# A change to a kernel

A Trainium2 kernel in raw Bass. Each change is traced through the code before it is run; then its result is given, and at the end why.

## The inputs

The reference program's inputs, by name, type and shape:

~~~text
L0_attn_x: float32 [8, 2048, 512]
L0_attn_A: float32 [64, 64]
L0_attn_dt_A: float32 []
L0_attn_B_w: float32 [64, 512]
L0_attn_B_b: float32 [64]
L0_attn_C_w: float32 [64, 512]
L0_attn_C_b: float32 [64]
L0_attn_D_w: float32 [512, 64]
L0_attn_D_b: float32 [512]
L0_attn_conv_w: float32 [512, 1, 3]
L0_attn_conv_b: float32 [512]
L0_attn_gate_w: float32 [1024, 512]
L0_attn_gate_b: float32 [1024]
L0_attn_ln_in_g: float32 [512]
L0_attn_ln_in_b: float32 [512]
L0_attn_ln_st_g: float32 [64]
L0_attn_ln_st_b: float32 [64]
L0_ffn_W: float32 [512, 512]
L0_ffn_b: float32 [512]
L0_ffn_V_r: float32 [512, 32]
L0_ffn_C: float32 [512, 32]
~~~

## The kernel

This version passes the check below. Parts that the changes do not touch are left out, as marked.

~~~python
# ... lines 1 to 3 stand in the diff
from concourse import mybir
ALU = mybir.AluOpType
ACT = mybir.ActivationFunctionType
F32 = mybir.dt.float32
I32 = mybir.dt.int32
AX_X = mybir.AxisListType.X
P = 128
B = 8
T = 2048
H = 512
S = 64
R = 32
KH = H // P
CT = 64
NC = T // CT
TOK = B * CT
NJ = TOK // P
BJ = B // NJ
EPS = 1e-5
SQUARINGS = 18
WIDE = S + 1
TERMS = 12
NQ = 4
QT = CT // NQ
PAIRS = CT // 2
CR, CE, CD, CM, CM2, SLOT = 0, 1, 2, 2 + S, 2 + 2 * S, 2 + 3 * S
OUT = [f"out{j}" for j in range(NJ)]
D_IN = [f"d_in{q}" for q in range(NQ)]
# ... lines 32 to 38 left out
M_USERS = [("ffn", m, "F", "abca"[m]) for m in range(KH)] + [("conv", k, "A", "de"[k % 2]) for k in range(KH)] \
# ... lines 40 to 42 left out
PE_FFN = (1, 2, 4, 5) + tuple(range(6, 18))
PE_W = range(9, 13)
PE_X = (18, 18, 21, 21)
PE_SSM = (19, 20, 22, 23)
PE_IG = range(24, 40)
PE_O = range(30, 46)
PE_B = range(40, 44)
PE_GATE = range(44, 60)
PE_D = (46, 50, 54, 58)
# ... lines 52 to 55 left out
V_XG = (29, 30, 33, 34, 37, 38, 41, 42)
# ... lines 57 to 64 stand in the diff
PE_W_LAST = (42, 43, 53)
PE_SSM_LAST = (48, 50, 57)
PE_O_LAST = (52, 54, 61)
# ... lines 68 to 83 stand in the diff
            return ctx.enter_context(nc.sbuf_tensor(name, shape, dt))
        def sem(name):
            return ctx.enter_context(nc.semaphore(name))
        ident = sb("ident", [P, P])
        gateT = sb("gateT", [P, KH, 2 * H])
        WT = sb("WT", [P, KH, H])
        BT = sb("BT", [P, KH, P])
# ... lines 91 to 97 left out
        dbias = sb("dbias", [P, 1])
# ... lines 99 to 102 left out
        AC = sb("AC", [S, S])
        MT = sb("MT", [S, S])
        Dcat = sb("Dcat", [P, 3 * S])
        Mscan = sb("Mscan", [P, 2, 2 * S])
        vT = sb("vT", [S, B])
        st_b_wide = sb("st_b_wide", [S, P])
        xa = sb("xa", [P, NJ, H])
        xc = sb("xc", [P, NJ, H])
        stats = sb("stats", [P, NJ, 2, 6])
# ... lines 112 to 118 stand in the diff
        xnT = sb("xnT", [P, KH, TOK])
        xnorm = [sb(f"xnorm{p}", [P, KH, TOK]) for p in range(2)]
        xg = sb("xg", [P, KH, TOK])
        G = [sb(f"G{p}", [P, KH, TOK]) for p in range(2)]
        cT = [sb(f"cT{p}", [S, TOK]) for p in range(2)]
        dT = sb("dT", [P, TOK])
        dtok = sb("dtok", [P, NQ, 3 * S])
        dw = sb("dw", [32, CT, SLOT])
        wtok = sb("wtok", [P, NQ, CD + S])
        wr = sb("wr", [P, NQ, P])
        ys = sb("ys", [P, TOK])
# ... lines 130 to 135 stand in the diff
        q = sb("q", [B, 1])
        banks = [ctx.enter_context(nc.psum_tensor(f"bank{n}", [P, TOK], F32)) for n in range(8)]
        scanP = banks[0]
        tbank = {}
        for n, (what, k, _) in enumerate(T_USERS):
            tbank[what, k] = banks[1 + n % 2]
        mbank = {(what, k): banks[{"a": 3, "b": 4, "c": 7, "d": 5, "e": 6}[bank]] for what, k, _, bank in M_USERS}
        cbank = [mbank["conv", k] for k in range(KH)]
# ... lines 144 to 150 stand in the diff
            ffn_mm silu_done gate_mm gates_done g_done
# ... lines 152 to 180 left out
        def wait_for(eng, name, per, n, k):
            v = n * per + k
            if isinstance(v, int) and v <= 0:
                return
            eng.wait_ge(s[name], v)
# ... lines 186 to 194 stand in the diff
            n = [u[:2] for u in users].index((what, k))
# ... lines 196 to 221 left out
        def _(sp):
# ... lines 223 to 234 left out
            sp.wait_ge(s["dve_cleared"], 1)
            sp.dma_start(BT[:, :, 0:S], by_rows(BT_d)).then_inc(s["bt_in"], 16)
            sp.dma_start(WT[:], by_rows(WT_d)).then_inc(s["weights_in"], 16)
            sp.dma_start(gateT[:], by_rows(gateT_d)).then_inc(s["gate_in"], 16)
# ... lines 239 to 246 stand in the diff
                hold(sp)
                wait_for(sp, "w_ready", CT, c, 2 if q == NQ - 1 else QT * (q + 1) + 2 - CT)
                sp.dma_start(dw[0:B, QT * q:QT * q + QT, CD:SLOT],
                             dtok[:, q, :]).then_inc(s[D_IN[q]], 16)
# ... lines 251 to 322 left out
        def _(pool):
# ... lines 324 to 327 left out
            nc.gpsimd.memset(dw[0:B, :, CE:CE + 1], (S * EPS) ** 0.5).then_inc(s["pool_cleared"], 1)
            pool.wait_ge(s["dve_cleared"], 1)
            def step(i, t):
                wait_for(pool, "q_ready", CT, i, t + 1)
# ... lines 332 to 352 stand in the diff
                col = lambda a, j: a[:, j:j + 1]
                half_power = lambda a, b, j: g.tensor_tensor(col(b, j), col(a, j), minus_half[:, j:j + 1], ALU.pow)
                first = [
                    lambda: g.tensor_scalar(nm, m0, scale[0], None, ALU.mult),
                    lambda: g.tensor_scalar(both, var, scale[1] * (1.0 + EPS), EPS * EPS, ALU.mult, ALU.add),
# ... lines 358 to 366 stand in the diff
                    lambda: half_power(both, rr, 0),
# ... lines 368 to 375 left out
                    lambda: g.tensor_tensor(bx, nm, r1, ALU.mult),
# ... lines 377 to 383 stand in the diff
                    if "F" in parts:
# ... lines 385 to 394 left out
            iteration(NC - 1, "FC")
# ... lines 396 to 407 stand in the diff
                    wait_for(act, "zfill", KH, c + 1, KH)
                for j in tiles:
                    a_(z[:, j, :], xa[:, j, :], ACT.Identity, bias=ln[:, 5, j:j + 1],
                       scale=ln[:, 2, j:j + 1]).then_inc(s["xn_done"], 1)
# ... lines 412 to 425 left out
            def make_y(c, k):
                wait_for(act, "zfill", KH, c + 1, k + 1)
                wait_for(act, "xnorm_done", KH, c - 1, k + 1)
                a_(y[:, k, :, 1:CT + 1], tbank["z", k][:].rearrange("p (b t) -> p b t", b=B),
                   ACT.Identity, bias=v_("ln_b", k), scale=v_("ln_g", k)).then_inc(s["y_done"], 1)
# ... lines 431 to 435 left out
            def centre_tap(c, k):
                wait_for(act, "y_done", KH, c + 1, k + 1)
                if k == 0:
                    wait_for(act, "xg_done", KH, c, 0)
                elif k == 1:
                    wait_for(act, "dT_done", 1, c, 0)
                else:
                    wait_for(act, "xnorm_done", KH, c, k - 1)
                a_(cbank[k][:].rearrange("p (b t) -> p b t", b=B), y[:, k, :, 1:CT + 1],
                   ACT.Identity, bias=v_("conv_b", k), scale=v_("conv_w1", k)).then_inc(s["t1_done"], 1)
            def copy_xnT(c, k):
                wait_for(act, "xfill", KH, c, k + 1)
                wait_for(act, "ffn_mm", KH, c, 0)
                nc.scalar.copy(xnT[:, k, :], tbank["x", k][:]).then_inc(s["xnT_done"], 1)
            def input_gate(c, m):
                wait_for(act, "ig_mm", KH, c, m + 1)
                bank = mbank["ig", m] if c else ibank[m]
                a_(bank[:], bank[:], ACT.Tanh, scale=0.5,
                   bias=v_("in_gate_b", m)).then_inc(s["igs_done"], 1)
            def copy_c(c, p):
                wait_for(act, "c_mm", 1, c, 1)
                wait_for(act, "ys_done", 1, c - 1, 0)
                a_(cT[p][:], mbank["c", 0][0:S, :], ACT.Identity, bias=sm("C_b"), scale=0.5).then_inc(s["cT_done"], 1)
            def copy_dT(c):
                wait_for(act, "b_mm", 1, c, 1)
# ... lines 461 to 466 stand in the diff
                    wait_for(act, D_IN[q], 16, c, 0)
                nc.scalar.copy(dtok[:, 2 * h:2 * h + 2, :],
                               tbank["d", h][:, 0:6 * S].rearrange("p (q e) -> p q e", q=2)
                               ).then_inc(s["dtok_done"], 1)
# ... lines 471 to 493 left out
            for b in range(B // 2):
                p0 = CT * (b % BJ)
                act.dma_start(xa[p0:p0 + CT, b // BJ, :], x[b, 0:CT, :]).then_inc(s["xa_in"], 16)
# ... lines 497 to 504 stand in the diff
                a_(halo[:, k, :, 1:2 * NC + 1], hbank[k][:].rearrange("p (b m) -> p b m", b=B), ACT.Identity,
                   bias=v_("ln_b", k), scale=v_("ln_g", k)).then_inc(s["y_done"], 1)
            def first_taps(c):
                for k in range(2):
                    make_y(c, k)
                for k in range(2):
                    centre_tap(c, k)
# ... lines 512 to 536 stand in the diff
# ... lines 537 to 558 left out
# ... lines 559 to 564 stand in the diff
# ... lines 565 to 591 left out
            for q in range(NQ):
# ... lines 593 to 595 left out
                a_(wr[:, q, 0:S], wtok[:, q, CD:CD + S], ACT.Copy,
                   scale=wtok[:, q, CR:CR + 1]).then_inc(s["last_wr"], 1)
                wait_for(act, "last_wT", 1, q, 1)
                bank = last_w[q][0:S, 0:P]
                a_(bank, bank, ACT.Identity, bias=sm("st_b"), scale=sm("st_g")).then_inc(s["last_sn"], 1)
        @block.vector
# ... lines 602 to 610 stand in the diff
# ... lines 611 to 618 left out
            V.memset(st_b_wide[:], 1.0).then_inc(s["dve_cleared"], 1)
            for k in range(KH):
# ... lines 621 to 638 stand in the diff
            TH, HH = TOK // 2, H // 2
# ... lines 640 to 648 left out
            def right_tap(c, k, h, p):
                wait_for(dve, "conv_half", 2 * KH, c, 2 * k + h + 1)
                rows = slice(B // 2 * h, B // 2 * (h + 1))
                bank = cbank[k][:, TH * h:TH * (h + 1)].rearrange("p (b t) -> p b t", b=B // 2)
                ins = V.scalar_tensor_tensor(out=xnorm[p][:, k, TH * h:TH * (h + 1)].rearrange("p (b t) -> p b t", b=B // 2),
                                             in0=y[:, k, rows, 2:CT + 2], scalar=v_("conv_w2", k), in1=bank,
                                             op0=ALU.mult, op1=ALU.add)
                if h:
                    ins.then_inc(s["xnorm_done"], 1)
# ... lines 658 to 735 left out
            def square_sum(i, t):
                wait_for(dve, "w_ready", CT, i, t + 1)
                w_eps = dw[0:B, t, CE:CD + S]
                V.scalar_tensor_tensor(out=wq[:], in0=w_eps, scalar=1.0 / S, in1=w_eps, op0=ALU.mult, op1=ALU.mult,
                                       accum_out=q[:]).then_inc(s["q_ready"], 1)
# ... lines 741 to 747 stand in the diff
                V.scalar_tensor_tensor(out=dw[0:B, t, CD:CM], in0=dw[0:B, before, CM:CM2], scalar=r,
                                       in1=dw[0:B, t, CD:CM], op0=ALU.mult, op1=ALU.add).then_inc(s["w_ready"], 1)
# ... lines 750 to 781 left out
            def vec_op(k):
                wait_for(dve, "vec_ready", 1, k, 0)
# ... lines 784 to 791 stand in the diff
            link(V.tensor_scalar(pick[:], mask[:], -1.0, 1.0, ALU.mult, ALU.add))
            link(V.tensor_tensor(pick[:], pick[:], sm("inv"), ALU.add))
            link(V.tensor_reduce(absrow[:, 3:4], pick[:], AX_X, ALU.min))
# ... lines 795 to 859 stand in the diff
            link(V.tensor_scalar(Dcat[0:S, S:2 * S], AC[:], sm("st_g"), None, ALU.mult))
            assert done[0] == SETUP_M
            for h in range(2):
                gated_x(0, 2, h, 0)
# ... lines 864 to 883 stand in the diff
                    if A:
                        if t in conv_at:
                            k, part = divmod(conv_at.index(t), 4)
                            if part < 2:
# ... lines 888 to 895 stand in the diff
# ... lines 896 to 921 left out
        def _(pe):
# ... lines 923 to 944 left out
            def fill_o(c, j, m, i, middle):
# ... lines 946 to 948 left out
                ins = tp(tbank["o", j][:, P * m:P * m + P], sgT[:, m, P * j:P * j + P], ident[:])
# ... lines 950 to 958 stand in the diff
                         dT[:, P * q:P * q + P], Dcat[:],
                         start=True, stop=True)
                if q % 2:
                    ins.then_inc(s["dfill"], 1)
            def ffn(c, m, k, i, middle):
# ... lines 964 to 969 stand in the diff
                    ins.then_inc(s["ffn_mm"], 1)
# ... lines 971 to 976 stand in the diff
                    ins.then_inc(s["gate_mm"], 1)
            def in_gate(c, m, k, p, i, middle):
                if c == 0:
                    pe.wait_ge(s["xnorm_done"], k + 1)
                elif k == 0:
                    wait_for(pe, "xnorm_done", KH, c, KH)
                    wait_bank(pe, M_USERS, "ig", m, i, middle)
                ins = mm((mbank["ig", m] if c else ibank[m])[:], gateT[:, k, H + P * m:H + P * m + P], xnorm[p][:, k, :],
                         start=(k == 0), stop=(k == KH - 1))
                if k == KH - 1:
                    ins.then_inc(s["ig_mm"], 1)
            def b_proj(c, k, i, middle):
                if k == 0:
                    wait_bank(pe, M_USERS, "b", 0, i, middle)
                wait_for(pe, "xg_done", KH, c, k + 1)
                ins = mm(mbank["b", 0][:], BT[:, k, :], xg[:, k, :], start=(k == 0), stop=(k == KH - 1))
# ... lines 993 to 999 stand in the diff
                if k == KH - 1:
                    ins.then_inc(s["c_mm"], 1)
# ... lines 1002 to 1047 left out
                ins.then_inc(s["zfill"], 1)
# ... lines 1049 to 1078 stand in the diff
                    pe.wait_ge(s["wprime_done"], KH)
# ... lines 1080 to 1082 left out
                        in_gate(0, *IG0[piece], 0, -1, False)
# ... lines 1084 to 1126 stand in the diff
                        if t in PE_SSM:
                            ssm(i - 1, PE_SSM.index(t), i, middle)
                    if A:
# ... lines 1130 to 1136 stand in the diff
                        gate(i, m, k, p, i, middle)
# ... lines 1138 to 1143 left out
                            last_fill_o(PE_O_LAST.index(t))
# ... lines 1145 to 1156 stand in the diff
            iteration(1, 1, "ASFC", False)
# ... lines 1158 to 1163 left out
            last_fill_o(3)
# ... lines 1165 to 1176 stand in the diff
    a = {k: np.asarray(v) for k, v in inputs.items()}
# ... lines 1178 to 1189 left out
        np.broadcast_to(powers, (S, SQUARINGS)), np.broadcast_to(halves, (S, SQUARINGS))], axis=1)
# ... lines 1191 to 1205 left out
~~~

## The check

Each version is built for the chip and then run in the instruction-level simulator with its race detector on. The run must end, and the outputs must be finite and agree with the reference within bounds. A version can fail by a data race, a semaphore race, a deadlock, NaN or inf, wrong values, a read of memory that it has not written, or a refusal by the build. The simulator fills memory that was never written with NaN and refuses most reads of bytes that still belong to an earlier tile. The race detector takes semaphore waits and drains, with what follows from them, as order. Queue order serves between TensorE's matmuls and transposes, except in the row-tile case below; on another engine it does not order a compute instruction's write after an earlier compute instruction's read, whatever the distance. It also counts as data races, when nothing orders them, two engines on one PSUM bank and 32-partition quadrant, reads included; two matmuls from different row tiles of one tiling mode into one bank and quadrant; and two Pool instructions in which different Q7 cores both read or both write the same 16 partitions, the cores being counted from each operand's start partition. A wait on an engine's compute instruction covers its earlier compute instructions. Most reads of SBUF or PSUM bytes last written under another tensor's name are refused, padding included.

## Change 1, to the kernel above

~~~diff
--- before.py
+++ after.py
@@ -1,3 +1,4 @@
+import math
 from contextlib import ExitStack
 import numpy as np
 import concourse.bass as bass
@@ -57,8 +58,8 @@
 V_ADD = (35, 36, 39, 40, 43, 44, 47, 48)
 V_G = (49, 50, 53, 54, 57, 58, 61, 62)
 POOL_LN = range(34, 46)
-PE_Z_FIRST = (3, 3, 6, 6)
-V_CONV_FIRST = range(7, 23)
+PE_Z_FIRST = (6, 6, 8, 8)
+V_CONV_FIRST = range(9, 25)
 PE_GATE_LAST = (21, 24, 25, 26) + tuple(range(29, 41))
 V_G_LAST = (29, 30, 34, 37, 38, 41, 42, 45)
 LAST = NC - 1
@@ -68,16 +69,28 @@
 V_YS_LAST = (46, 49, 56)
 V_SG_LAST = (50, 51, 52, 53, 59, 60)
 V_ADD_LAST = (54, 55, 57, 58, 62, 63)
-PE_HALO = (0, 1, 2, 3)
-PE_Z0 = (4, 5, 6, 7)
-DVE_WPRIME = (0, 1, 2, 3)
-DVE_CONV = (6, 8, 10, 12)
+PE_FFN_FIRST = range(5, 21)
+PE_C_FIRST = (21, 22, 23, 24)
+PE_X_FIRST = (18, 18, 23, 23)
+PE_IG_FIRST = range(25, 41)
+PE_B_FIRST = (41, 42, 43, 45)
+PE_D_FIRST = (48, 51, 54, 58)
+V_XG_FIRST = (31, 32, 35, 36, 39, 40, 43, 44)
+DIRECT = 8
+PE_BREST0 = (0, 0, 1, 1)
+PE_D0 = (3, 3, 3)
+PE_LOW_RANK = (0, 1)
+PE_HALO = (2, 2, 3, 3)
+PE_Z0 = (4, 4, 5, 5)
+DVE_STATS1 = (0, 0, 1, 1)
+DVE_WPRIME = (2, 3, 3, 4)
+DVE_CONV = (5, 6, 7, 9)
 IG0 = tuple((m, k) for k in range(KH) for m in range(3)) + tuple((3, k) for k in range(KH))
-PE_IG0 = (8, 9, 9, 10, 10, 11, 12, 12, 13, 14, 14, 15, 15, 16, 16, 17)
-PE_X0 = (13, 13, 15, 15)
-DVE_XG0 = (16, 17)
-DVE_STATS2 = (15, 16, 17, 17)
-DVE_VEC = (8, 9, 10, 11)
+PE_IG0 = (6, 7, 8, 8, 9, 10, 11, 11, 12, 13, 14, 14, 15, 16, 16, 17)
+PE_X0 = (10, 10, 12, 12)
+DVE_XG0 = (16, 16)
+DVE_STATS2 = (13, 14, 14, 15)
+SERIES = [1.0 / math.factorial(n) for n in range(TERMS + 1)]
 def build(nc, x, ident_d, gateT_d, WT_d, VT_d, CrT_d, BT_d, CwT_d, DT_d, vec_d, small_d, Bb_d, out):
     with ExitStack() as ctx:
         def sb(name, shape, dt=F32):
@@ -112,7 +125,7 @@
         mv = sb("mv", [P, NJ, 2])
         sums = sb("sums", [P, 2, NJ])
         unused = sb("unused", [P, H])
-        ln = sb("ln", [P, 7, NJ])
+        ln = sb("ln", [P, 9, NJ])
         z = sb("z", [P, NJ, H])
         y = sb("y", [P, KH, B, CT + 2])
         halo = sb("halo", [P, KH, B, 2 * NC + 2])
@@ -130,6 +143,9 @@
         sgT = sb("sgT", [P, KH, TOK])
         VT, CrT = sgT[0:R, 0, :], sgT[0:R, 1, :]
         As, XX = (sgT[0:S, k, 0:2 * S].rearrange("p (a b) -> p a b", a=2) for k in (2, 3))
+        A2 = sgT[0:S, 2, 2 * S:4 * S]
+        Bs = sgT[0:S, 2, 4 * S:7 * S].rearrange("p (a b) -> p a b", a=3)
+        A34 = sgT[0:S, 3, 2 * S:5 * S].rearrange("p (a b) -> p a b", a=3)
         o = sb("o", [P, NJ, H])
         wT = sb("wT", [P, 32 + WIDE])
         wq = sb("wq", [B, S + 1])
@@ -144,7 +160,9 @@
         wbank = [banks[3 + k] for k in range(KH)]
         hbank = [banks[n] for n in (7, 1, 2, 3)]
         ibank = [banks[n] for n in (3, 4, 7, 5)]
+        b0bank = mbank["b", 0]
         names = """held consts vec_ready bt_in gate_in vc_in weights_in halo_in xa_in xc_in dve_cleared pool_cleared pe_setup dve_setup halo_zeroed wprime_mm wprime_done bt_steps
+            hmean_done hvar_done b0_mm dT0_done dfirst_mm dfirst_done q0_mm q0_done
             p_ready r_ready w_ready q_ready wT_ready rest_ready a_ready
             stats_done mv_done mean_done var_done ln_done z_done zfill y_done halo_y t1_done conv_half xnorm_done xn_done xfill xnT_done
             ig_mm igs_done xg_done b_mm dT_done dfill dtok_done c_mm cT_done
@@ -186,9 +204,9 @@
         def wait_ln(eng, n, k):
             if n >= 0:
                 if n < 3:
-                    k = {LN_Z: SETUP_LN_Z, LN_OPS: SETUP_LN}.get(k, k)
-                wait_for(eng, "ln_done", 1, (0, SETUP_LN_Z, SETUP_LN_Z + SETUP_LN)[n] if n < 3
-                         else SETUP_LN_Z + 2 * SETUP_LN + LN_OPS * (n - 3), k)
+                    k = {LN_Z: (HALO_LN, SETUP_LN_Z, SETUP_LN_Z)[n], LN_OPS: (HALO_LN, SETUP_LN, SETUP_LN)[n]}.get(k, k)
+                wait_for(eng, "ln_done", 1, (0, HALO_LN, HALO_LN + SETUP_LN)[n] if n < 3
+                         else HALO_LN + 2 * SETUP_LN + LN_OPS * (n - 3), k)
         def hold(eng):
             eng.sem_inc(s["held"], 1)
         def wait_bank(eng, users, what, k, i, middle):
@@ -239,8 +257,13 @@
             for dst, src in [(CwT[:, :, 0:S], by_rows(CwT_d)), (DT[0:WIDE, :], DT_d)]:
                 sp.dma_start(dst, src).then_inc(s["gate_in"], 16)
             def send_d(c, q):
-                if isinstance(c, int) and c == 0:
+                if c == 0:
                     sp.wait_ge(s["pool_cleared"], 3)
+                    if q == 0:
+                        sp.wait_ge(s["q0_done"], 1)
+                        sp.dma_start(dw[0:B, DIRECT:QT, CD:SLOT],
+                                     dtok[0:B * (QT - DIRECT), 0, :]).then_inc(s[D_IN[0]], 16)
+                        return
                 wait_for(sp, "dtok_done", 2, c, q // 2 + 1)
                 hold(sp)
                 wait_for(sp, W_IN[q], 16, c, 0)
@@ -332,21 +355,24 @@
                 nc.gpsimd.tensor_tensor(dw[0:B, t, CR:CR + 1], q[:], minus_half[0:B, 0:1],
                                         ALU.pow).then_inc(s["r_ready"], 1)
             def ln_op(n, k):
-                if n < 3:
+                nm, a, r1, both, rr, bx, bz, rr0, bz0 = (ln[:, a, :] for a in range(9))
+                if n in (1, 2):
                     m0, scale, var = mv[:, :, 0], (-1.0, 1.0), mv[:, :, 1]
                 else:
                     m0, scale, var = sums[:, 0, :], (None, 1.0 / H), sums[:, 1, :]
-                nm, a, r1, both, rr, bx, bz = (ln[:, a, :] for a in range(7))
-                if n >= 3:
                     nm = m0
+                if n == 0:
+                    rr, bz = rr0, bz0
                 if k == 0:
-                    if n < 3:
-                        wait_for(pool, "mv_done", NJ, n, NJ)
+                    if n == 0:
+                        pool.wait_ge(s["hvar_done"], NJ)
+                    elif n < 3:
+                        wait_for(pool, "mv_done", NJ, n - 1, NJ)
                     else:
                         wait_for(pool, "var_done", NJ, n - 3, NJ)
                     wait_for(pool, "xn_done", NJ, n - 1, 0)
                 wait_ln(pool, n, k)
-                if k == (3 if n < 3 else 2):
+                if n > 1 and k == 2:
                     wait_for(pool, "z_done", NJ, n, 0)
                 hold(pool)
                 g = nc.gpsimd
@@ -358,9 +384,13 @@
                     lambda: g.tensor_scalar(a, var, scale[1], EPS, ALU.mult, ALU.add),
                 ]
                 whole = lambda a, b: g.tensor_tensor(b, a, minus_half[:], ALU.pow)
-                ins = (first + [
+                ins = (first[1:2] + [
                     lambda: whole(both, rr),
                     lambda: g.tensor_tensor(bz, nm, rr, ALU.mult),
+                ] if n == 0 else first[0:2] + [
+                    lambda: whole(both, rr),
+                    lambda: g.tensor_tensor(bz, nm, rr, ALU.mult),
+                    first[2],
                     lambda: whole(a, r1),
                     lambda: g.tensor_tensor(bx, nm, r1, ALU.mult),
                 ] if n < 3 else first[1:] + [
@@ -377,7 +407,7 @@
                 ])[k]()
                 ins.then_inc(s["ln_done"], 1)
             for n in range(3):
-                for k in range(SETUP_LN if n else SETUP_LN_Z):
+                for k in range(SETUP_LN if n else HALO_LN):
                     ln_op(n, k)
             def iteration(i, parts):
                 for t in range(CT):
@@ -396,12 +426,22 @@
         @block.scalar
         def _(act):
             a_ = nc.scalar.activation
-            def normalise_z(n, src=xa, dst=z):
+            def normalise_z(n):
                 wait_ln(act, n, LN_Z)
                 wait_for(act, "xfill", KH, n - 1, 0)
+                src, dst, rr, bz = (xc, o, 7, 8) if n == 0 else (xa, z, 4, 6)
                 for j in range(NJ):
-                    a_(dst[:, j, :], src[:, j, :], ACT.Identity, bias=ln[:, 6, j:j + 1],
-                       scale=ln[:, 4, j:j + 1]).then_inc(s["z_done"], 1)
+                    a_(dst[:, j, :], src[:, j, :], ACT.Identity, bias=ln[:, bz, j:j + 1],
+                       scale=ln[:, rr, j:j + 1]).then_inc(s["z_done"], 1)
+            def halo_sums():
+                act.wait_ge(s["halo_in"], 16 * B)
+                for j in range(NJ):
+                    a_(G[0][:, j, :], xc[:, j, :], ACT.Copy, scale=-1.0 / H,
+                       accum_out=sums[:, 0, j:j + 1]).then_inc(s["hmean_done"], 1)
+                act.wait_ge(s["hmean_done"], NJ)
+                for j in range(NJ):
+                    a_(G[0][:, j, :], xc[:, j, :], ACT.Square, bias=sums[:, 0, j:j + 1],
+                       accum_out=sums[:, 1, j:j + 1]).then_inc(s["hvar_done"], 1)
             def normalise_x(c, tiles):
                 if tiles[0] == 0:
                     wait_ln(act, c + 1, LN_OPS)
@@ -461,6 +501,27 @@
                 a_(dT[:].rearrange("p (q b t) -> p b q t", q=NQ, b=B),
                    mbank["b", 0][:].rearrange("p (b q t) -> p b q t", q=NQ, b=B),
                    ACT.Identity, bias=dbias[:]).then_inc(s["dT_done"], 1)
+            def copy_dT_first():
+                act.wait_ge(s["b0_mm"], 1)
+                a_(dT[:, 0:P].rearrange("p (h b t) -> p b h t", h=2, b=B),
+                   b0bank[:, 0:P].rearrange("p (b h t) -> p b h t", h=2, b=B),
+                   ACT.Identity, bias=dbias[:]).then_inc(s["dT0_done"], 1)
+            def copy_dT_rest():
+                act.wait_ge(s["b_mm"], 1)
+                a_(dT[:, P:].rearrange("p (q b t) -> p b q t", q=NQ - 1, b=B),
+                   b0bank[:, P:].rearrange("p (b q t) -> p b q t", q=NQ - 1, b=B),
+                   ACT.Identity, bias=dbias[:]).then_inc(s["dT_done"], 1)
+            def copy_first_slots(u):
+                act.wait_ge(s["dfirst_mm"], u + 1)
+                nc.scalar.copy(dw[0:B, 2 * u:2 * u + 2, CD:SLOT],
+                               ibank[u][0:B, 0:6 * S].rearrange("p (t e) -> p t e", t=2)
+                               ).then_inc(s["dfirst_done"], 1)
+            def copy_dtok_first():
+                act.wait_ge(s["q0_mm"], 1)
+                nc.scalar.copy(dtok[0:B * (QT - DIRECT), 0, :], tbank["d", 0][0:B * (QT - DIRECT), 0:3 * S]
+                               ).then_inc(s["q0_done"], 1)
+                act.wait_ge(s["dfill"], 1)
+                nc.scalar.copy(dtok[:, 1, :], tbank["d", 0][:, 3 * S:6 * S]).then_inc(s["dtok_done"], 1)
             def copy_dtok(c, h):
                 wait_for(act, "dfill", 2, c, h + 1)
                 for q in range(2 * h, 2 * h + 2):
@@ -497,8 +558,8 @@
             act.wait_ge(s["dve_cleared"], 1)
             a_(xg[0:1, 0, 0:1], ones[0:1, 0:1], ACT.Silu)
             act.wait_ge(s["consts"], 16 * 4)
-            act.wait_ge(s["vec_ready"], VEC_OPS)
-            normalise_z(0, xc, o)
+            halo_sums()
+            normalise_z(0)
             normalise_z(1)
             for k in range(KH):
                 act.wait_ge(s["zfill"], k + 1)
@@ -512,25 +573,27 @@
             act.wait_ge(s["halo_zeroed"], KH)
             act.wait_ge(s["y_done"], KH)
             copy_halo(0)
+            act.wait_ge(s["vec_ready"], VEC_OPS)
             act.wait_ge(s["wprime_done"], KH)
-            for k in range(KH):
+            for k in range(3):
                 make_y(0, k)
                 centre_tap(0, k)
             normalise_x(0, range(NJ))
-            input_gate(0, 0)
-            copy_xnT(0, 0)
-            copy_xnT(0, 1)
-            input_gate(0, 1)
-            input_gate(0, 2)
-            copy_xnT(0, 2)
-            copy_xnT(0, 3)
-            input_gate(0, 3)
+            make_y(0, 3)
+            centre_tap(0, 3)
+            for k in range(KH):
+                copy_xnT(0, k)
+            for m in range(KH):
+                input_gate(0, m)
             act.wait_ge(s["dve_setup"], SETUP_M + 2)
-            copy_dT(0)
-            copy_dtok(0, 0)
+            copy_dT_first()
+            act.wait_ge(s["pool_cleared"], 3)
+            for u in range(DIRECT // 2):
+                copy_first_slots(u)
+            copy_dT_rest()
+            copy_dtok_first()
             copy_dtok(0, 1)
             normalise_z(2)
-            copy_c(0, 0)
             def iteration(i, p, parts):
                 A, F, C = ("A" in parts), ("F" in parts), ("C" in parts)
                 if A:
@@ -559,6 +622,8 @@
                 if A:
                     for k in range(KH):
                         copy_xnT(i + 1, k)
+                    if i == 0:
+                        copy_c(0, 0)
                     if "S" in parts:
                         row_means(i + 3)
                     input_gate(i + 1, 0)
@@ -602,9 +667,11 @@
         def _(dve):
             done = [0]
             def link(ins):
+                mark(ins)
+                dve.wait_ge(s["dve_setup"], done[0])
+            def mark(ins):
                 done[0] += 1
                 ins.then_inc(s["dve_setup"], 1)
-                dve.wait_ge(s["dve_setup"], done[0])
             V = nc.vector
             V.memset(ones[:], 1.0)
             V.memset(wT[:], 0.0)
@@ -621,18 +688,15 @@
                 V.memset(halo[:, k, :, 0:2 * NC + 2:2 * NC + 1], 0.0).then_inc(s["halo_zeroed"], 1)
             dve.wait_ge(s["consts"], 16 * 4)
             dve.wait_ge(s["dve_cleared"], 1)
-            V.memset(ys[S:WIDE, :], 0.5)
-            def half_stats(n, src, j, h):
-                if j == 0 and h == 0:
-                    wait_for(dve, "mv_done", NJ, n, 0)
-                V.bn_stats(stats[:, j, h, :], src[:, j, H // 2 * h:H // 2 * (h + 1)]).then_inc(s["stats_done"], 1)
             def bn_stats(n, j, h):
                 if j == 0 and h == 0:
                     wait_for(dve, "xa_in", 16 * B, n, 0)
-                half_stats(n, xa, j, h)
+                    wait_for(dve, "mv_done", NJ, n - 1, 0)
+                V.bn_stats(stats[:, j, h, :], xa[:, j, H // 2 * h:H // 2 * (h + 1)]).then_inc(s["stats_done"], 1)
             def aggregate(n):
-                wait_for(dve, "stats_done", 2 * NJ, n, 2 * NJ)
-                wait_ln(dve, n - 1, 3)
+                wait_for(dve, "stats_done", 2 * NJ, n - 1, 2 * NJ)
+                if n == 2:
+                    wait_ln(dve, 1, 5)
                 hold(dve)
                 for j in range(NJ):
                     V.bn_aggr(mv[:, j, :], stats[:, j, :, :].rearrange("p h e -> p (h e)")).then_inc(s["mv_done"], 1)
@@ -741,7 +805,9 @@
             def even_step(i, t):
                 before = (t - 1) % CT
                 r = dw[0:B, before, CR:CR + 1]
-                if i == 0 and t == 0:
+                if i == 0 and t < DIRECT:
+                    dve.wait_ge(s["dfirst_done"], t // 2 + 1)
+                if i == 0 and t == DIRECT:
                     wait_for(dve, D_IN[0], 16, i, 16)
                 wait_for(dve, "r_ready", CT, i, t)
                 wait_for(dve, "a_ready", PAIRS, i, t // 2)
@@ -784,8 +850,12 @@
                 vec_ops[k]().then_inc(s["vec_ready"], 1)
             link(V.tensor_scalar(As[:].rearrange("p a b -> p (a b)"), small[:, 0:2 * S], sm("dt"), None, ALU.mult))
             link(V.tensor_reduce(absrow[:, 0:1], As[:, 0, :], AX_X, ALU.add, apply_absolute_value=True))
+            vec_op(0)
+            vec_op(1)
             dve.wait_ge(s["pe_setup"], 1)
             link(V.tensor_reduce(absrow[0:1, 1:2], scanP[0:1, 0:S], AX_X, ALU.max))
+            vec_op(2)
+            vec_op(3)
             dve.wait_ge(s["pe_setup"], 2)
             link(V.tensor_copy(absrow[:, 2:3], scanP[0:S, 0:1]))
             link(V.tensor_scalar(mask[:], sm("pow"), absrow[:, 2:3], None, ALU.is_lt))
@@ -795,65 +865,91 @@
             link(V.tensor_scalar(absrow[:, 4:5], absrow[:, 3:4], 1.0, None, ALU.min))
             link(V.tensor_scalar(As[:].rearrange("p a b -> p (a b)"), As[:].rearrange("p a b -> p (a b)"),
                                  absrow[:, 4:5], None, ALU.mult))
-            link(V.tensor_copy(XX[:, 0, :], ident[0:S, 0:S]))
+            assert done[0] == SETUP_A
+            def horner(a, part, src, c):
+                return V.scalar_tensor_tensor(out=Bs[:, a, :], in0=src, scalar=SERIES[c] / SERIES[4 * a],
+                                              in1=ident[0:S, 0:S] if part == 1 else Bs[:, a, :],
+                                              op0=ALU.mult, op1=ALU.add)
+            for a in (2, 1, 0):
+                mark(horner(a, 1, As[:, 0, :], 4 * a + 1))
+            dve.wait_ge(s["pe_setup"], 3)
+            link(V.tensor_copy(A2, scanP[0:S, 0:2 * S]))
+            assert done[0] == SETUP_A2
+            for a in (2, 1, 0):
+                mark(horner(a, 2, A2[:, 0:S], 4 * a + 2))
+            vec_op(4)
+            dve.wait_ge(s["pe_setup"], 4)
+            link(V.tensor_copy(A34.rearrange("p a b -> p (a b)"), scanP[0:S, 2 * S:5 * S]))
+            link(horner(2, 3, A34[:, 0, :], 11))
+            link(horner(2, 4, A34[:, 1, :], 12))
+            assert done[0] == SETUP_H2
+            mark(horner(1, 3, A34[:, 0, :], 7))
+            mark(horner(0, 3, A34[:, 0, :], 3))
+            dve.wait_ge(s["pe_setup"], 5)
+            dve.wait_ge(s["dve_setup"], done[0])
+            link(V.scalar_tensor_tensor(out=Bs[:, 1, :], in0=scanP[0:S, 5 * S:6 * S], scalar=SERIES[8] / SERIES[4],
+                                        in1=Bs[:, 1, :], op0=ALU.mult, op1=ALU.add))
+            assert done[0] == SETUP_H1
+            bn_stats(1, 0, 0)
+            dve.wait_ge(s["pe_setup"], 6)
+            link(V.scalar_tensor_tensor(out=XX[:, 0, :], in0=scanP[0:S, 6 * S:7 * S], scalar=SERIES[4],
+                                        in1=Bs[:, 0, :], op0=ALU.mult, op1=ALU.add))
+            assert done[0] == SETUP_H0
+            bn_stats(1, 0, 1)
+            dve.wait_ge(s["pe_setup"], 7)
+            link(V.tensor_copy(XX[:, 1, :], scanP[0:S, 7 * S:8 * S]))
+            assert done[0] == SETUP_X
+            bn_stats(1, 1, 0)
+            bn_stats(1, 1, 1)
+            vec_op(5)
+            vec_op(6)
+            V.memset(ys[S:WIDE, :], 0.5)
             V.tensor_copy(Dcat[0:S, 0:S], ident[0:S, 0:S])
-            assert done[0] == SETUP_SERIES
-            for n in range(TERMS, 0, -1):
-                dve.wait_ge(s["pe_setup"], 3 + TERMS - n)
-                link(V.scalar_tensor_tensor(out=XX[:, 0, :], in0=scanP[0:S, 0:S], scalar=1.0 / n,
-                                            in1=ident[0:S, 0:S], op0=ALU.mult, op1=ALU.add))
-                for first, stage, src in ((0, 0, xc), (NJ, 1, xa)):
-                    piece = TERMS - n - first
-                    if piece == 0:
-                        dve.wait_ge(*((s["xa_in"], 16 * B) if stage else (s["halo_in"], 16 * B)))
-                    if piece in range(NJ):
-                        half_stats(stage, src, piece, 0)
-                        half_stats(stage, src, piece, 1)
-                    if piece == NJ:
-                        aggregate(stage)
-                for k in range(VEC_OPS):
-                    if DVE_VEC[k // 2] == TERMS - n:
-                        vec_op(k)
-            dve.wait_ge(s["pe_setup"], 3 + TERMS)
-            link(V.tensor_copy(XX[:, 1, :], scanP[0:S, 0:S]))
             for n in range(SQUARINGS):
-                dve.wait_ge(s["pe_setup"], 4 + TERMS + n)
+                dve.wait_ge(s["pe_setup"], 8 + n)
                 link(V.copy_predicated(XX[:].rearrange("p a b -> p (a b)"),
                                        mask[:, n:n + 1].bitcast(I32).to_broadcast([S, 2 * S]),
                                        scanP[0:S, 0:2 * S]))
-                if n < 3:
-                    if n == 0:
+                if n == 0:
+                    for h in range(2):
+                        bn_stats(1, 2, h)
+                if n == 1:
+                    for h in range(2):
+                        bn_stats(1, 3, h)
+                    aggregate(1)
+                if n in (2, 3, 4):
+                    if n == 2:
                         dve.wait_ge(s["bt_in"], 16)
                         ins = V.tensor_reduce(btmp[:], BT[:, :, 0:S], AX_X, ALU.add)
                     else:
-                        dve.wait_ge(s["bt_steps"], n)
-                        if n == 1:
+                        dve.wait_ge(s["bt_steps"], n - 2)
+                        if n == 3:
                             ins = V.tensor_scalar(btmp[:], btmp[:], -0.5 / S, None, ALU.mult)
                         else:
                             ins = V.scalar_tensor_tensor(out=BT[:, :, 0:S], in0=BT[:, :, 0:S], scalar=0.5,
                                                          in1=btmp[:].unsqueeze(2).to_broadcast([P, KH, S]),
                                                          op0=ALU.mult, op1=ALU.add)
                     ins.then_inc(s["bt_steps"], 1)
-                if n in DVE_WPRIME:
-                    k = DVE_WPRIME.index(n)
-                    dve.wait_ge(s["weights_in"], 16)
-                    dve.wait_ge(s["wprime_mm"], k + 1)
-                    V.tensor_tensor(WT[:, k, :], WT[:, k, :], wbank[k][:], ALU.add).then_inc(s["wprime_done"], 1)
+                for k in range(KH):
+                    if DVE_WPRIME[k] == n:
+                        dve.wait_ge(s["weights_in"], 16)
+                        dve.wait_ge(s["wprime_mm"], k + 1)
+                        V.tensor_tensor(WT[:, k, :], WT[:, k, :], wbank[k][:], ALU.add).then_inc(s["wprime_done"], 1)
                 if n in DVE_CONV:
                     for h in range(2):
                         left_tap(0, DVE_CONV.index(n), h)
-                if n - 1 in DVE_CONV:
                     for h in range(2):
-                        right_tap(0, DVE_CONV.index(n - 1), h, 0)
+                        right_tap(0, DVE_CONV.index(n), h, 0)
                 for j in range(NJ):
                     if DVE_STATS2[j] == n:
                         for h in range(2):
                             bn_stats(2, j, h)
                 if n == DVE_STATS2[-1]:
                     aggregate(2)
-                if n in DVE_XG0:
-                    for h in range(2):
-                        gated_x(0, DVE_XG0.index(n), h, 0)
+                for m in range(2):
+                    if DVE_XG0[m] == n:
+                        for h in range(2):
+                            gated_x(0, m, h, 0)
             link(V.tensor_reduce(absrow[:, 5:6], XX[:, 0, :], AX_X, ALU.add))
             link(V.tensor_scalar(absrow[:, 6:7], absrow[:, 5:6], -1.0 / S, None, ALU.mult))
             link(V.tensor_scalar(AC[:], XX[:, 0, :], absrow[:, 6:7], None, ALU.add))
@@ -864,20 +960,22 @@
             dve.wait_ge(s["pe_setup"], SQ_END + 1)
             link(V.tensor_copy(MT[:], scanP[0:S, S:2 * S]))
             link(V.tensor_copy(dbias[0:S, :], scanP[0:S, 0:1]))
-            for h in range(2):
-                gated_x(0, 3, h, 0)
             dve.wait_ge(s["pe_setup"], SQ_END + 2)
-            link(V.tensor_copy(Dcat[0:S, 2 * S:], scanP[0:S, 4 * S:5 * S]))
-            dve.wait_ge(s["pe_setup"], SQ_END + 3)
             link(V.tensor_copy(vT[:], scanP[0:S, 2 * S:2 * S + B]))
             dve.wait_ge(s["pool_cleared"], 3)
             link(V.tensor_copy(dw[0:B, CT - 1, CM:CM2], scanP[0:B, 3 * S:4 * S]))
+            dve.wait_ge(s["pe_setup"], SQ_END + 3)
+            link(V.tensor_copy(Dcat[0:S, 2 * S:], scanP[0:S, 4 * S:5 * S]))
+            for h in range(2):
+                gated_x(0, 3, h, 0)
+            dve.wait_ge(s["pe_setup"], SQ_END + 4)
             link(V.tensor_copy(Mscan[0:32, :, :], scanP[0:32, 4 * S:8 * S].rearrange("p (h e) -> p h e", h=2)))
             assert done[0] == SETUP_END
             def iteration(i, p, parts):
                 A, F, C = ("A" in parts), ("F" in parts), ("C" in parts)
                 gate_at = V_G if A else V_G_LAST
                 conv_at = V_CONV if i else V_CONV_FIRST
+                xg_at = V_XG if i else V_XG_FIRST
                 for t in range(CT):
                     if F:
                         (odd_step if t % 2 else even_step)(i, t)
@@ -888,8 +986,8 @@
                                 left_tap(i + 1, k, part)
                             else:
                                 right_tap(i + 1, k, part - 2, 1 - p)
-                        if t in V_XG:
-                            gated_x(i + 1, *divmod(V_XG.index(t), 2), 1 - p)
+                        if t in xg_at:
+                            gated_x(i + 1, *divmod(xg_at.index(t), 2), 1 - p)
                     if F:
                         if t in gate_at:
                             gated_silu(i, *divmod(gate_at.index(t), 2), p)
@@ -950,9 +1048,9 @@
                 if m == KH - 1:
                     ins.then_inc(s["ofill"], 1)
             def fill_d(c, q, i, middle):
-                if q == 0:
+                if q == 0 or c == 0:
                     wait_for(pe, "dT_done", 1, c, 1)
-                if q % 2 == 0:
+                if q % 2 == 0 or c == 0:
                     wait_bank(pe, T_USERS, "d", q // 2, i, middle)
                     hold(pe)
                 ins = mm(tbank["d", q // 2][:, 3 * S * (q % 2):3 * S * (q % 2 + 1)],
@@ -964,6 +1062,8 @@
                 if k == 0:
                     wait_for(pe, "xnT_done", KH, c, KH)
                     wait_bank(pe, M_USERS, "ffn", m, i, middle)
+                    if c == 0:
+                        pe.wait_ge(s["dfirst_done"], DIRECT // 2)
                 ins = mm(mbank["ffn", m][:], WT[:, k, P * m:P * m + P], xnT[:, k, :],
                          start=(k == 0), stop=(k == KH - 1))
                 if k == KH - 1:
@@ -971,6 +1071,8 @@
             def gate(c, m, k, p, i, middle):
                 if k == 0:
                     wait_bank(pe, M_USERS, "gate", m, i, middle)
+                    if c == 0 and m == 1:
+                        pe.wait_ge(s["cT_done"], 1)
                 ins = mm(mbank["gate", m][:], gateT[:, k, P * m:P * m + P], xnorm[p][:, k, :],
                          start=(k == 0), stop=(k == KH - 1))
                 if k == KH - 1:
@@ -993,7 +1095,9 @@
                 if k == KH - 1:
                     ins.then_inc(s["b_mm"], 1)
             def c_proj(c, k, p, i, middle):
-                if k == 0:
+                if k == 0 and c == 0:
+                    pe.wait_ge(s["silu_done"], 2)
+                elif k == 0:
                     wait_bank(pe, M_USERS, "c", 0, i, middle)
                 ins = mm(mbank["c", 0][:], CwT[:, k, :], xnorm[p][:, k, :],
                          start=(k == 0), stop=(k == KH - 1))
@@ -1049,30 +1153,56 @@
             pe.wait_ge(s["vc_in"], 16 * 2)
             def low_rank(k):
                 mm(wbank[k][:], VT[:, P * k:P * k + P], CrT[:], start=True, stop=True).then_inc(s["wprime_mm"], 1)
-            for k in range(2):
-                low_rank(k)
+            def b_first(k):
+                pe.wait_ge(s["xg_done"], k + 1)
+                ins = mm(b0bank[:, 0:P], BT[:, k, :], xg[:, k, :].rearrange("p (b q t) -> p b q t", b=B, q=NQ)[:, :, 0, :],
+                         start=(k == 0), stop=(k == KH - 1))
+                if k == KH - 1:
+                    ins.then_inc(s["b0_mm"], 1)
+            def b_rest(k):
+                ins = mm(b0bank[:, P:], BT[:, k, :], xg[:, k, :].rearrange("p (b t) -> p b t", b=B)[:, :, QT:CT],
+                         start=(k == 0), stop=(k == KH - 1))
+                if k == KH - 1:
+                    ins.then_inc(s["b_mm"], 1)
+            def first_slots(u):
+                pe.wait_ge(s["dT0_done"], 1)
+                for t in range(2 * u, 2 * u + 2):
+                    ins = mm(ibank[u][0:B, 3 * S * (t % 2):3 * S * (t % 2 + 1)], dT[:, t:B * DIRECT:DIRECT], Dcat[:],
+                             start=True, stop=True)
+                ins.then_inc(s["dfirst_mm"], 1)
+            low_rank(0)
             pe.wait_ge(s["consts"], 16 * 4)
             pe.wait_ge(s["dve_setup"], 2)
             tp(scanP[0:1, 0:S], absrow[:, 0:1], ident[0:S, 0:S]).then_inc(s["pe_setup"], 1)
             pe.wait_ge(s["dve_setup"], 3)
             mm(scanP[0:S, 0:1], ones[0:1, 0:S], absrow[0:1, 1:2], start=True, stop=True
                ).then_inc(s["pe_setup"], 1)
-            for k in range(2, KH):
-                low_rank(k)
-            for n in range(TERMS):
-                pe.wait_ge(s["dve_setup"], SETUP_SERIES + n)
-                mm(scanP[0:S, 0:S], As[:, 1, :], XX[:, 0, :], start=True, stop=True
-                   ).then_inc(s["pe_setup"], 1)
-            pe.wait_ge(s["dve_setup"], SETUP_SERIES + TERMS)
-            tp(scanP[0:S, 0:S], XX[:, 0, :], ident[0:S, 0:S]).then_inc(s["pe_setup"], 1)
+            low_rank(1)
+            pe.wait_ge(s["dve_setup"], SETUP_A)
+            mm(scanP[0:S, 0:S], As[:, 1, :], As[:, 0, :], start=True, stop=True)
+            mm(scanP[0:S, S:2 * S], As[:, 0, :], As[:, 1, :], start=True, stop=True).then_inc(s["pe_setup"], 1)
+            pe.wait_ge(s["dve_setup"], SETUP_A2)
+            mm(scanP[0:S, 2 * S:3 * S], As[:, 1, :], A2[:, 0:S], start=True, stop=True)
+            mm(scanP[0:S, 3 * S:4 * S], A2[:, S:], A2[:, 0:S], start=True, stop=True)
+            mm(scanP[0:S, 4 * S:5 * S], A2[:, 0:S], A2[:, S:], start=True, stop=True).then_inc(s["pe_setup"], 1)
+            pe.wait_ge(s["dve_setup"], SETUP_H2)
+            mm(scanP[0:S, 5 * S:6 * S], A34[:, 2, :], Bs[:, 2, :], start=True, stop=True).then_inc(s["pe_setup"], 1)
+            pe.wait_ge(s["dve_setup"], SETUP_H1)
+            mm(scanP[0:S, 6 * S:7 * S], A34[:, 2, :], Bs[:, 1, :], start=True, stop=True).then_inc(s["pe_setup"], 1)
+            pe.wait_ge(s["dve_setup"], SETUP_H0)
+            tp(scanP[0:S, 7 * S:8 * S], XX[:, 0, :], ident[0:S, 0:S]).then_inc(s["pe_setup"], 1)
             for n in range(SQUARINGS):
-                pe.wait_ge(s["dve_setup"], SETUP_SERIES + TERMS + 1 + n)
+                pe.wait_ge(s["dve_setup"], SETUP_X + n)
                 mm(scanP[0:S, 0:S], XX[:, 1, :], XX[:, 0, :], start=True, stop=True)
                 mm(scanP[0:S, S:2 * S], XX[:, 0, :], XX[:, 1, :], start=True, stop=True
                    ).then_inc(s["pe_setup"], 1)
+                for k in range(2):
+                    if PE_LOW_RANK[k] == n:
+                        low_rank(2 + k)
                 for k in range(KH):
                     if PE_HALO[k] == n:
                         fill_halo(k)
+                for k in range(KH):
                     if PE_Z0[k] == n:
                         fill_z(0, k, -1, False)
                 if n == PE_IG0[0]:
@@ -1084,43 +1214,58 @@
                 for k in range(KH):
                     if PE_X0[k] == n:
                         fill_x(0, k, -1, False)
+            pe.wait_ge(s["bt_steps"], 3)
+            for k in range(2):
+                b_first(k)
             pe.wait_ge(s["dve_setup"], SETUP_M)
             M = Dcat[0:S, S:2 * S]
-            pe.wait_ge(s["vec_ready"], VEC_OPS)
             tp(scanP[0:S, S:2 * S], M, ident[0:S, 0:S])
             mm(scanP[0:S, 0:1], AC[:], sm("st_b"), start=True, stop=False)
+            pe.wait_ge(s["vec_ready"], VEC_OPS)
             mm(scanP[0:S, 0:1], Bb[:], ones[0:1, 0:1], start=False, stop=True).then_inc(s["pe_setup"], 1)
-            pe.wait_ge(s["bt_steps"], 3)
-            b_proj(0, 0, -1, False)
+            mm(scanP[0:S, 2 * S:2 * S + B], AC[:], st_b_wide[:, 0:B], start=True, stop=True)
+            mm(scanP[0:B, 3 * S:4 * S], st_b_wide[:, 0:B], AC[:], start=True, stop=True).then_inc(s["pe_setup"], 1)
+            b_first(2)
             pe.wait_ge(s["dve_setup"], SETUP_M + 2)
             mm(scanP[0:S, 4 * S:5 * S], MT[:], M, start=True, stop=True).then_inc(s["pe_setup"], 1)
-            for k in range(1, KH):
-                b_proj(0, k, -1, False)
-            pe.wait_ge(s["dve_setup"], SETUP_M + 3)
-            for q in range(NQ):
-                fill_d(0, q, -1, False)
-            mm(scanP[0:S, 2 * S:2 * S + B], AC[:], st_b_wide[:, 0:B], start=True, stop=True)
-            mm(scanP[0:B, 3 * S:4 * S], st_b_wide[:, 0:B], AC[:], start=True, stop=True)
+            b_first(3)
+            pe.wait_ge(s["dve_setup"], SETUP_M + 5)
             for h in range(2):
                 ins = mm(scanP[0:32, 4 * S + 2 * S * h:6 * S + 2 * S * h], MT[:, 32 * h:32 * h + 32], Dcat[0:S, S:3 * S],
                          start=True, stop=True)
             ins.then_inc(s["pe_setup"], 1)
+            first_slots(0)
             pe.wait_ge(s["dve_setup"], SETUP_END)
             mm(scanP[0:B, 0:2 * S], vT[:], Dcat[0:S, S:], start=True, stop=True).then_inc(s["p_ready"], 1)
-            pe.wait_ge(s["dve_setup"], SETUP_END)
-            for k in range(KH):
-                c_proj(0, k, 0, -1, False)
+            for u in range(1, DIRECT // 2):
+                first_slots(u)
+            def first_quarter_rest():
+                mm(tbank["d", 0][0:B * (QT - DIRECT), 0:3 * S], dT[:, B * DIRECT:P], Dcat[:],
+                   start=True, stop=True).then_inc(s["q0_mm"], 1)
             def iteration(i, p, parts, middle):
                 A, F, C = ("A" in parts), ("F" in parts), ("C" in parts)
                 gate_at = PE_GATE if A else PE_GATE_LAST
+                ffn_at, x_at, ig_at, b_at, d_at = ((PE_FFN, PE_X, PE_IG, PE_B, PE_D) if i else
+                                                   (PE_FFN_FIRST, PE_X_FIRST, PE_IG_FIRST, PE_B_FIRST, PE_D_FIRST))
                 for t in range(CT):
                     if F:
                         if t > 0 and t % 2 == 0:
                             look_ahead(i, t // 2 - 1)
                         if t == 0 and (middle or i > 0):
                             look_ahead(i - 1, PAIRS - 1)
-                        if t in PE_FFN:
-                            ffn(i, *divmod(PE_FFN.index(t), KH), i, middle)
+                        if i == 0:
+                            for k in range(KH):
+                                if PE_BREST0[k] == t:
+                                    b_rest(k)
+                            if PE_D0[0] == t:
+                                first_quarter_rest()
+                            for q in range(1, NQ):
+                                if PE_D0[q - 1] == t:
+                                    fill_d(0, q, -1, False)
+                            if t in PE_C_FIRST:
+                                c_proj(0, PE_C_FIRST.index(t), 0, i, middle)
+                        if t in ffn_at:
+                            ffn(i, *divmod(ffn_at.index(t), KH), i, middle)
                     if C:
                         if t in PE_W:
                             fill_w(i - 1, PE_W.index(t), i, middle)
@@ -1130,7 +1275,7 @@
                         for k in range(KH):
                             if (PE_Z if i else PE_Z_FIRST)[k] == t:
                                 fill_z(i + 1, k, i, middle)
-                            if PE_X[k] == t:
+                            if x_at[k] == t:
                                 fill_x(i + 1, k, i, middle)
                     if F and t in gate_at:
                         m, k = divmod(gate_at.index(t), KH)
@@ -1145,12 +1290,12 @@
                     if C and t in PE_O:
                         fill_o(i - 1, *divmod(PE_O.index(t), KH), i, middle)
                     if A:
-                        if t in PE_IG:
-                            in_gate(i + 1, *divmod(PE_IG.index(t), KH), 1 - p, i, middle)
-                        if t in PE_B:
-                            b_proj(i + 1, PE_B.index(t), i, middle)
-                        if t in PE_D:
-                            fill_d(i + 1, PE_D.index(t), i, middle)
+                        if t in ig_at:
+                            in_gate(i + 1, *divmod(ig_at.index(t), KH), 1 - p, i, middle)
+                        if t in b_at:
+                            b_proj(i + 1, b_at.index(t), i, middle)
+                        if t in d_at:
+                            fill_d(i + 1, d_at.index(t), i, middle)
                         if t in PE_C:
                             c_proj(i + 1, PE_C.index(t), 1 - p, i, middle)
             iteration(0, 0, "ASF", False)
@@ -1165,12 +1310,18 @@
 LN_OPS = 12
 LN_Z = 7
 SETUP_LN = 7
-SETUP_LN_Z = 5
+SETUP_LN_Z = 4
+HALO_LN = 3
 VEC_OPS = 7
-SETUP_SERIES = 11
-SETUP_M = SETUP_SERIES + TERMS + 1 + SQUARINGS + 4
+SETUP_A = 10
+SETUP_A2 = SETUP_A + 4
+SETUP_H2 = SETUP_A2 + 6
+SETUP_H1 = SETUP_H2 + 3
+SETUP_H0 = SETUP_H1 + 1
+SETUP_X = SETUP_H0 + 1
+SETUP_M = SETUP_X + SQUARINGS + 4
 SETUP_END = SETUP_M + 6
-SQ_END = 3 + TERMS + SQUARINGS
+SQ_END = 7 + SQUARINGS
 def kernel(**inputs):
     import concourse.bacc as _bacc
     from concourse.bass_utils import run_bass_kernel_spmd as _run
~~~

### Trace

1. The diff, hunk by hunk.
   - Slot tables: later z/conv slots in iteration 0, new `*_FIRST` tables, `DIRECT = 8`, `SERIES`.
   - Buffers: `ln` grows to 9 rows; `A2`, `Bs` and `A34` are views in `sgT`; `b0bank` is `mbank["b", 0]`; there are eight new semaphores.
   - `wait_ln`, `ln_op`: halo norm (n = 0) takes 3 ops, from `sums`.
   - `send_d`: quarter 0 sends only steps 8 to 15, after `q0_done`.
   - ACT: `halo_sums`, split dT copies, direct slot copies, `copy_dtok_first`, `copy_c(0, 0)` moved into iteration 0.
   - DVE: `mark`, grouped power series, reordered stats, taps and final setup.
   - PE: grouped series matmuls, `b_first`/`b_rest`, `first_slots`, `first_quarter_rest`, reordered final setup, new iteration 0 slots.
   - Constants: `SETUP_*`, `SQ_END = 7 + SQUARINGS`.

2. Do the setup counts agree? The links up to the second `As` scaling are As, absrow 0, 1, 2, mask, pick, pick, absrow 3, absrow 4, As, which is 10 = `SETUP_A`. Three marks and the A2 copy give 14. Three marks, the A34 copy and two horners give 20. Two marks and one link give 23, then 24, then 25 = `SETUP_X`. Adding 18 + 4 gives `SETUP_M` = 47 and `SETUP_END` = 53. On `pe_setup`, the series ends at 7, the squarings reach 25 = `SQ_END`, and four further increments reach 29. The last DVE wait is `SQ_END + 4` = 29. The counts close.

3. Is the series right? `Bs[2]` collects terms 8 to 12 over SERIES[8], `Bs[1]` adds A^4 times it with SERIES[8]/SERIES[4], and the last combination uses SERIES[4]. `A34[:, 2, :]` is `A2[:, 0:S]`.T @ A2T, the transpose of A^4, so as lhsT it multiplies by A^4. Scan columns end at 8S = 512, one bank. Each in-place `Bs` update has a `link` between it and its predecessor: the A2 copy, the A34 copy, the link of `horner(2, 3)` itself, or the explicit wait on `done[0]`. That closes both values and order.

4. Is the direct layout right? `b_first` writes columns in (b, 16 t) order. `copy_dT_first` reorders to (h, b, 8 t). `dT[:, t:64:8]` then takes eight batch columns, and `dT[:, 64:128]` gives 64 rows (b, t), matching `dtok[0:64, 0, :]` into `dw[0:B, 8:16, ...]`. `b_rest` covers 8 × 48 = 384 columns, and `copy_dT_rest` splits them as (b, 3, 16). This agrees.

5. Are `ibank` banks free for `first_slots`? `b_first(3)` waits `xg_done` 4 earlier on PE, so the gated_x reads of all four banks are finished. `ffn` in iteration 0 waits `dfirst_done` 4 before reuse. The ACT read of bank 5 is followed by `centre_tap(1, 0)`, which waits `y_done` of a later ACT instruction and so covers it. Closed. The bank of "c" is on left-out lines, so the `cT_done` arrangement cannot be judged.

6. Final setup on bank 0, first pair. PE issues the group
   `mm(scanP[0:S, 0:1], Bb[:], ones[0:1, 0:1], start=False, stop=True).then_inc(s["pe_setup"], 1)`
   and brings `pe_setup` to 26. The next PE lines are
   `mm(scanP[0:S, 2 * S:2 * S + B], AC[:], st_b_wide[:, 0:B], ...)` and `mm(scanP[0:B, 3 * S:4 * S], ...)`, with no wait between. DVE waits `SQ_END + 1` = 26 and then runs
   `link(V.tensor_copy(MT[:], scanP[0:S, S:2 * S]))` and the `dbias` copy from `scanP[0:S, 0:1]`.
   Is anything ordering the DVE read against the two new writes? The columns differ (64 to 127 and 0, against 128 to 135 and 192 to 255), but the bank is 0 in both and partitions 0 to 63 overlap. PE's last wait on DVE before these writes is `SETUP_M`, 47, and `MT` is link 48. `vec_ready` belongs to `vec_op`s already issued before the squarings. Nothing orders them. The old code held these two matmuls behind `SETUP_M + 3`. The Trainium skill's PSUM page says that different engines on one bank and quadrant collide even at disjoint columns, and that guarding must be by bank and quadrant.

7. Next pair. PE waits `SETUP_M + 2` = 49, that is MT and dbias copied, and writes `scanP[0:S, 4 * S:5 * S]`. DVE waits 27 and reads `scanP[0:S, 2 * S:2 * S + B]` for `vT`, link 50, and `scanP[0:B, 3 * S:4 * S]`, link 51. `pe_setup` 27 was raised before the 4S matmul, so that read can overlap the write. Unordered as well. The later `SETUP_M + 5` wait covers links up to the `Dcat` copy and closes only the last matmuls.

8. `tbank["d", 0]`. At t = 3 PE runs `first_quarter_rest()`, writing `[0:64, 0:192]` and raising `q0_mm`, then at once `fill_d(0, 1, ...)`, writing `[:, 192:384]` of the same bank. ACT's `copy_dtok_first` reads `[0:64, 0:192]` after `q0_mm`. Does `fill_d`'s `dT_done` 1 order it? `dT_done` comes from `copy_dT_rest`, which precedes `copy_dtok_first` on ACT, so it does not. `wait_bank` is unchanged and cannot name the new `q0_done`, which only `send_d` awaits. Same kind of conflict, quadrants 0 and 1.
   The first write into that bank is safer. It lacks `wait_bank`, but `xg_done` implies `igs_done`, and ACT issues all `copy_xnT(0, k)` before the input gates.

9. Could something else stop the run earlier? `halo_sums` waits `hmean_done` 4 before its bias read, and pool waits `hvar_done` 4. The first link's reader on `send_d`, `q0_done`, is raised after `q0_mm` at t = 3, while even step 8 needs it, and the direct steps use `dfirst_done`. No cycle appears in the printed lines. No operand seen breaks an engine rule.

10. Weighing: bank 0 in the final setup is met first, with PE writing beside the DVE `MT` read and no wait on any schedule. The `vT` reads and the d bank in iteration 0 follow with the same fault. No printed wait closes any of the three, so the race detector is expected to report a PSUM bank conflict.

Verdict before the run: it fails with a data race (chance of passing: 5 in 100).

### Result

The version failed with a data race.

~~~text
PsumBankConflict: PSUM bank conflict (core 0): DVE READ(bank0) and the earlier PE WRITE(bank0) both use PSUM bank 0, partitions 0-31, and nothing orders them: the earlier instruction is PE instruction #120 and engine DVE is only synchronized with PE instructions through #119.
Prior Instruction I-29680 :  PE Matmult out=[dt.float32@bank0_set+128:[[512, 64], [1, 8]]] in=[dt.float32@st_b_wide_set:[[128, 64], [1, 8]], dt.float32@AC_set:[[64, 64], [1, 64]]] start_tensor_calc=True stop_tensor_calc=True tile_size=(64, 64) tile_position=(0, 0) 
Current Instruction I-12002 : DVE TensorCopy wait:S[pe_setup]>=26 out=[dt.float32@MT_set:[[64, 64], [1, 64]]] in=[dt.float32@bank0_set+64:[[512, 64], [1, 64]]]  update:S[dve_setup]++1
~~~

## Trying a fix

Step 6 found this: PE #120 writes bank0 columns 128 to 135 while the DVE `MT` read waits only for `pe_setup` 26. Steps 7 and 8 name the same slip. Each repair here orders access to the bank: a count of 27, `SETUP_M + 4` and `q0_done` supply it.

~~~diff
--- before.py
+++ after.py
@@ -958,5 +958,5 @@
             for h in range(2):
                 gated_x(0, 2, h, 0)
-            dve.wait_ge(s["pe_setup"], SQ_END + 1)
+            dve.wait_ge(s["pe_setup"], SQ_END + 2)
             link(V.tensor_copy(MT[:], scanP[0:S, S:2 * S]))
             link(V.tensor_copy(dbias[0:S, :], scanP[0:S, 0:1]))
@@ -1227,5 +1227,5 @@
             mm(scanP[0:B, 3 * S:4 * S], st_b_wide[:, 0:B], AC[:], start=True, stop=True).then_inc(s["pe_setup"], 1)
             b_first(2)
-            pe.wait_ge(s["dve_setup"], SETUP_M + 2)
+            pe.wait_ge(s["dve_setup"], SETUP_M + 4)
             mm(scanP[0:S, 4 * S:5 * S], MT[:], M, start=True, stop=True).then_inc(s["pe_setup"], 1)
             b_first(3)
@@ -1260,4 +1260,5 @@
                             if PE_D0[0] == t:
                                 first_quarter_rest()
+                                pe.wait_ge(s["q0_done"], 1)
                             for q in range(1, NQ):
                                 if PE_D0[q - 1] == t:
~~~

Both small matmuls now finish before `MT` is read, the 4S matmul follows links 50 and 51, and `fill_d(0, 1)` follows the quarter 0 copy. Counts stay unchanged, and none of the awaited instructions needs a later PE instruction, so no cycle appears. The remaining risk is a hidden fault in iteration 0: `wait_bank` and the bank of the moved c projection are left out, so a deadlock or another bank conflict is possible. Chance of passing: 68 in 100.

The patched version deadlocked.

~~~text
DeadlockException: Deadlock detected!
simulate(): machine quiescent with 23 timeline(s) still parked — deadlock:
  core 0 I-100: parked on SemWait { wait: SyncWait { sync_type: semaphore, id: 145, ant_name: Some("xn_done"), wait_mode: sem_ge_imm, wait_value: Some(8), wait_reg: None }, receive_overhead_ns: 0 }
  core 0 I-12103: parked on SemWait { wait: SyncWait { sync_type: semaphore, id: 126, ant_name: Some("p_ready"), wait_mode: sem_ge_imm, wait_value: Some(6), wait_reg: None }, receive_overhead_ns: 7 }
  core 0 I-12104: parked on DeviceAcquire { device: Engine { engine: DVE, component: WAIT_STAGE }, role: OTHER, parts: DeviceParts { mask: 65535, mode: 0 } }
  core 0 I-12106: parked on DeviceAcquire { device: Engine { engine: DVE, component: WAIT_STAGE }, role: OTHER, parts: DeviceParts { mask: 65535, mode: 0 } }
[cut]
~~~

### A second try, on top of the first

The first patch removed the reported bank conflict: the run gets past `MT`, and a deadlock that it hid now shows. DVE is parked on `p_ready` 6; the PE entry is cut. Setup raises `p_ready` once for two steps, so 6 likely means steps 10 and 11, with PE stopped near step 9. There `ffn(0, 1)` calls `wait_bank`, which likely demands `cT_done` 1 from the preceding user, c. The change moved `c_proj(0)` to steps 21 to 24 on that same queue, so its copy cannot come first. The true preceding user of bank 4 is `first_slots(1)`, covered by `dfirst_done` 4. A repair must drop only this stale wait. An input gate sharing the bank of c would need `cT_done` 1 earlier than `gate(0, 1)`, so that is guarded too.

~~~diff
--- before.py
+++ after.py
@@ -1062,5 +1062,6 @@
                 if k == 0:
                     wait_for(pe, "xnT_done", KH, c, KH)
-                    wait_bank(pe, M_USERS, "ffn", m, i, middle)
+                    if not (c == 0 and m == 1):
+                        wait_bank(pe, M_USERS, "ffn", m, i, middle)
                     if c == 0:
                         pe.wait_ge(s["dfirst_done"], DIRECT // 2)
@@ -1084,4 +1085,6 @@
                     wait_for(pe, "xnorm_done", KH, c, KH)
                     wait_bank(pe, M_USERS, "ig", m, i, middle)
+                    if i == 0 and mbank["ig", m] is mbank["c", 0]:
+                        pe.wait_ge(s["cT_done"], 1)
                 ins = mm((mbank["ig", m] if c else ibank[m])[:], gateT[:, k, H + P * m:H + P * m + P], xnorm[p][:, k, :],
                          start=(k == 0), stop=(k == KH - 1))
~~~

Without the stale wait PE can reach step 21, where `silu_done` 2 protects bank 4 before `c_proj(0)`; `dfirst_done` 4 still protects the feed-forward write. The input gate guard adds no cycle, because ACT issues `copy_c(0, 0)` before `input_gate(1, 0)`. The risk is that the diagnosis rests on left-out bank lists and a cut message, and that a later reuse in iteration 0 hides another fault. Chance of passing: 60 in 100.

The patched version passed the check.

The run confirms the whole patch, which was not run on a chip. The patch cures the bank conflict and ends the deadlock. The conflict was a missing order; the deadlock was likely a stale wait, and dropping the wait for `ffn(0, 1)` was a guess at left-out lines. It gives up overlap: `MT` waits for two more matmuls, and PE stops for `q0_done`. No run tested that last wait or the input gate guard alone, and the guard may be inert.

## Why change 1 failed

First fault: the check and the Trainium skill's PSUM page give the rule that two engines on one bank and 32-partition quadrant collide whatever the columns. Before the change, the two small matmuls stood behind `pe.wait_ge(s["dve_setup"], SETUP_M + 3)`, after the `MT` and `dbias` copies. The results on a chip could be wrong as well: the same page measures `PSUM_COLLISION`, with mostly wrong data in the reads, when such accesses coincide.

Second fault: an engine's queue cannot wait for a result that its own later instruction must start. Before the change `c_proj(0)` and `copy_c(0, 0)` stood in the setup, ahead of `ffn(0, 1)`, so a wait for that copy was met. The bank bookkeeping behind `wait_bank` is left out; that it asked for this copy is likely, and the passing run bears it out.

The trace in hindsight. Step 6 decided it and names the reported pair.

Step 7, the `vT` and `dw` reads beside the `4 * S` matmul, stands by the code; the patched version orders it, but no run reported it. Step 8, the `tbank["d", 0]` race, is likely and not reported by a run either; it rests partly on the left-out body of `wait_bank`.

Step 9 found no cycle in the printed lines. The second run deadlocked, and the likely wait sits in left-out lines. Step 5 came nearest: it left the bank of "c" and the `cT_done` arrangement open, which is where the second fault likely lay.

To carry over. When a matmul is moved ahead of a semaphore wait, check every read or write of that PSUM bank and quadrant by another engine that is no longer ordered against it, even at disjoint columns. When one is moved later in its queue, check each wait now ahead of it that counts on its result.
